# A change to a kernel

A Trainium2 kernel in raw Bass. Each change is traced through the code before it is run; then its result is given, and at the end why.

## The inputs

The reference program's inputs, by name, type and shape:

~~~text
x: float32 [8, 64, 64, 96]
L0_conv_in_proj_w: float32 [384, 96]
L0_conv_conv_w: float32 [192, 1, 3, 3]
L0_conv_conv_b: float32 [192]
L0_conv_x_proj_w: float32 [4, 38, 192]
L0_conv_dt_projs_w: float32 [4, 192, 6]
L0_conv_dt_projs_b: float32 [4, 192]
L0_conv_A_logs: float32 [768, 16]
L0_conv_Ds: float32 [768]
L0_conv_out_norm_w: float32 [192]
L0_conv_out_norm_b: float32 [192]
L0_conv_out_proj_w: float32 [96, 192]
L1_attn_Wqkv: float32 [96, 288]
L1_attn_bqkv: float32 [288]
L1_attn_Wff: float32 [96, 96]
L1_attn_bff: float32 [96]
L1_ffn_W1: float32 [384, 96]
L1_ffn_b1: float32 [384]
L1_ffn_W2: float32 [96, 384]
L1_ffn_b2: float32 [96]
~~~

## The kernel

This version passes the check below. Parts that the changes do not touch are left out, as marked.

~~~python
import concourse.bass as bass
from concourse import mybir
from contextlib import ExitStack
FP32 = mybir.dt.float32
BF16 = mybir.dt.bfloat16
FP16 = mybir.dt.float16
FP8 = mybir.dt.float8e5
ALU = mybir.AluOpType
ACT = mybir.ActivationFunctionType
ds = bass.ds
H = W = 64
L = H * W
C = 96
DI = 192
NSTATE = 16
RANK = 6
NK = 4
HEADS = 6
TILES = 3
SEG = 1024
NSEG = L // SEG
CH = 512
NCH = L // CH
SPLIT = 3
FF = 4 * C
PAD = H + 2
def at(ap, i):
    if isinstance(i, int):
        return ap[:, i]
    rest = "".join(f" d{n}" for n in range(len(ap.shape) - 2))
    if not rest:
        return ap[:, ds(i, 1)]
    names = rest.split()
    return ap[:, ds(i, 1)].rearrange(f"p o{rest} -> p (o {names[0]})" + "".join(" " + n for n in names[1:]))
# ... lines 35 to 42 left out
def phase1(nc, a, scan_in, gn, NP):
    ctx = ExitStack()
    with ctx:
# ... lines 46 to 49 left out
        ident = sb("p1_ident", [128, 128])
# ... lines 51 to 62 left out
        zeros = sb("p1_zeros", [128, SEG])
        pstat = ps("p1_pstat", [C, 2, 2])
        pproj = ps("p1_pproj", [128, 3, CH])
        pconv = ps("p1_pconv", [128, 4, CH])
        w_loaded = sem("p1_w_loaded")
        x_loaded = sem("p1_x_loaded")
# ... lines 69 to 91 left out
        def _(sp):
            for dst, src in ((w_in[:, :, :], a["w_in_x"]), (gmat[:, :], a["gmat"]), (ident[:, :], a["ident"]),
                             (taps[:, :, :], a["taps"]), (cbias[:, :], a["conv_b"])):
                sp.dma_start(dst, src).then_inc(w_loaded, 16)
            sp.sem_inc(stored0, 32)
            sp.sem_inc(stored, 48)
            with sp.Fori(0, NP) as p:
                sp.wait_ge(proj_mm, p * NJ + 1)
                for i in range(2):
                    sp.dma_start(xin[:, i, :], a["xT"][:, ds((p * 2 + i) * L, L)]).then_inc(x_loaded, 16)
                for t in range(TILES):
# ... lines 103 to 106 left out
                    sp.sem_inc(sp_tick, 1)
                    sp.wait_ge(flip_pool, q + 1)
                    for k in range(NK):
                        src = at(order[0][:, :, :], q % 2) if k == 0 else order[k][:, :]
                        dst = scan_in[ds((p * NK + k) * NSEG, NSEG), :, t, :].rearrange("s p j -> p s j")
# ... lines 112 to 120 left out
        def _(pool):
            nc.gpsimd.memset(padded[:, :, :, :], 0.0).then_inc(pad_zeroed, 1)
            nc.gpsimd.memset(zeros[:, :], 0.0).then_inc(pad_zeroed, 1)
            with pool.Fori(0, NP * TILES) as q:
                pool.wait_ge(silu_done, q * NCH + NCH + 4)
                pool.wait_ge(stored, q * 48 + 48)
                pool.sem_inc(pool_tick, 1)
                nc.gpsimd.tensor_copy(order[2][:, ::-1], at(order[0][:, :, :], q % 2)).then_inc(flip_pool, 1)
        @block.vector
        def _(dve):
            nc.vector.memset(eps[:, :], 1e-5).then_inc(diag_made, 1)
            dve.wait_ge(w_loaded, 80)
            for c in range(2):
                for tap in range(9):
                    nc.vector.tensor_scalar(diag[:, c, tap, :], ident[:, :], taps[:, c, tap:tap + 1], None,
                                            ALU.mult).then_inc(diag_made, 1)
            dve.sem_inc(proj_mm, 1)
            with dve.Fori(0, NP) as p:
                dve.wait_ge(x_loaded, p * 32 + 32)
                for i in range(2):
                    for c in range(NCH):
                        last = nc.vector.bn_stats(bst[:, i, c, :], xin[:, i, c * CH:(c + 1) * CH])
                last.then_inc(small, 1)
                dve.wait_ge(small, p * CHAIN + 1)
                dve.sem_inc(dve_tick, 1)
# ... lines 146 to 151 left out
                nc.vector.tensor_tensor(dev[:, :], mv[:, :, 0], gmean[:, :], ALU.subtract).then_inc(small, 1)
                dve.wait_ge(small, p * CHAIN + 4)
                nc.vector.tensor_tensor(dev[:, :], dev[:, :], dev[:, :], ALU.mult).then_inc(gn_done, 1)
                dve.wait_ge(gn_done, p * 3 + 1)
                nc.vector.tensor_tensor(wvar[:, :], dev[:, :], mv[:, :, 1], ALU.add).then_inc(small, 1)
                dve.wait_ge(sd_done, p + 1)
                nc.vector.reciprocal(gn[:, 0, ds(p * 2, 2)], gsd[:, :]).then_inc(gn_done, 1)
                dve.wait_ge(gn_done, p * 3 + 2)
                nc.vector.scalar_tensor_tensor(gn[:, 1, ds(p * 2, 2)], gmean[:, :], -1.0, gn[:, 0, ds(p * 2, 2)],
                                               ALU.mult, ALU.mult).then_inc(gn_done, 1)
                for t in range(TILES):
# ... lines 163 to 165 left out
                    x0 = at(order[0][:, :, :], q % 2).rearrange("p (h w) -> p w h", h=H)
# ... lines 167 to 170 left out
        def _(act):
            act.wait_ge(pad_zeroed, 1)
            act.sem_inc(proj_out, 3)
            act.sem_inc(silu_done, 4)
            with act.Fori(0, NP) as p:
# ... lines 176 to 179 left out
                for i in range(2):
                    nc.scalar.activation(xin[:, i, :], xin[:, i, :], ACT.Identity, bias=gn[:, 1, ds(p * 2 + i, 1)],
                                         scale=gn[:, 0, ds(p * 2 + i, 1)]).then_inc(normed, 1)
# ... lines 183 to 190 left out
                for j in range(NJ):
# ... lines 192 to 195 left out
                    nc.scalar.activation(at(order[0][:, :, :], (p * TILES + t) % 2)[:, c * CH:(c + 1) * CH],
# ... lines 197 to 199 left out
        def _(pe):
            pe.wait_ge(w_loaded, 80)
            pe.wait_ge(diag_made, 19)
            pe.sem_inc(conv_mm, NJ)
            with pe.Fori(0, NP) as p:
                pe.wait_ge(small, p * CHAIN + 2)
                nc.tensor.matmul(pstat[:, 0, :], gmat[:, :], mv[:, :, 0], start=True, stop=True).then_inc(stat_mm, 1)
                pe.wait_ge(small, p * CHAIN + 5)
                nc.tensor.matmul(pstat[:, 1, :], gmat[:, :], wvar[:, :], start=True, stop=True).then_inc(stat_mm, 1)
                pe.wait_ge(normed, p * 2 + 2)
                for j in range(NJ):
                    t, c = divmod(j, NCH)
                    pe.wait_ge(proj_out, p * NJ + j + 1)
                    cols = slice(c * CH, (c + 1) * CH)
                    if t < 2:
                        last = nc.tensor.matmul(pproj[:, j % 3, :], w_in[:, 0, :], xin[:, t, cols], start=True, stop=True)
                    else:
                        nc.tensor.matmul(pproj[:, j % 3, :], w_in[:, 1, :], xin[:, 0, cols], start=True, stop=False)
                        last = nc.tensor.matmul(pproj[:, j % 3, :], w_in[:, 2, :], xin[:, 1, cols], start=False, stop=True)
                    last.then_inc(proj_mm, 1)
                for j in range(NJ):
                    t, c = divmod(j, NCH)
                    if c == 0:
                        pe.wait_ge(proj_out, p * NJ + NCH * (t + 1) + 3)
                    pe.wait_ge(silu_done, p * NJ + j + 1)
                    for tap in range(9):
                        dy, dx = divmod(tap, 3)
                        last = nc.tensor.matmul(pconv[:, j % 4, :], diag[:, t // 2, tap, :],
                                                padded[:, t, 8 * c + dy:8 * c + dy + 8, dx:dx + W],
                                                start=(tap == 0), stop=(tap == 8))
                    last.then_inc(conv_mm, 1)
def phase2(nc, a, scan_in, scan_out, NP):
    NS = NP * NK * NSEG
# ... lines 233 to 240 stand in the diff
        x = sb("x", [128, 2, TILES, SEG])
        dt = sb("dt", [128, 2 * TILES, SEG])
        dtx = sb("dtx", [128, 2 * TILES, SEG])
        partsB = sb("partsB", [SPLIT * 32, 2, SEG], BF16)
        partsC = sb("partsC", [SPLIT * 32, 2, SEG], BF16)
        xdbl = sb("xdbl", [96, SEG])
        hi = sb("hi", [96, SEG], BF16)
        mid = sb("mid", [96, SEG], BF16)
        lo = sb("lo", [96, SEG], BF16)
        rest = sb("rest", [96, SEG])
        tail = sb("tail", [128, SEG])
        relu = sb("relu", [128, SEG])
        dA = sb("dA", [128, RING, SEG])
        h = sb("h", [128, RING, SEG])
        Cb = sb("Cb", [128, RING, SEG])
        prod = sb("prod", [128, RING, SEG])
        ybuf = sb("ybuf", [128, SEG])
        state = sb("state", [128, TILES * NSTATE])
        sel = sb("sel", [96, TILES, NSTATE, 128], BF16)
        ident = sb("ident", [128, 128])
        wx = sb("wx", [128, TILES, 96])
        wdt = sb("wdt", [2 * RANK, 128])
        bdt = sb("bdt", [128, NK * TILES])
        Aneg = sb("Aneg", [128, NK * TILES * NSTATE])
        bc = ps("bc", [128, 2, SEG])
        shared = ps("shared", [128, SEG])
        ysum = ps("ysum", [128, SEG])
        c_loaded = sem("c_loaded")
        a_ready = sem("a_ready")
        x_loaded = sem("x_loaded")
        wx_loaded = sem("wx_loaded")
        wdt_loaded = sem("wdt_loaded")
        parts_loaded = sem("parts_loaded")
        bc_ready = sem("bc_ready")
        shared_full = sem("shared_full")
        shared_free = sem("shared_free")
        hi_done = sem("hi_done")
        split_done = sem("split_done")
        sp_self = sem("sp_self")
        sp_done = sem("sp_done")
        dt_done = sem("dt_done")
        dtx_done = sem("dtx_done")
        exp_done = sem("exp_done")
        u_done = sem("u_done")
        scan_done = sem("scan_done")
        st_done = sem("st_done")
        st_zero = sem("st_zero")
        dve_tick = sem("dve_tick")
        p_done = sem("p_done")
        y_done = sem("y_done")
        y_evac = sem("y_evac")
        y_stored = sem("y_stored")
        block = ctx.enter_context(nc.Block())
        @block.sync
        def _(sp):
            for dst, src in ((sel[:, :, :, :], a["sel"]), (ident[:, :], a["ident"]), (bdt[:, :], a["dt_b"]),
                             (Aneg[:, :], a["A_logs"])):
                sp.dma_start(dst, src).then_inc(c_loaded, 16)
            def load_x(s, slot):
                sp.dma_start(at(x[:, :, :, :], slot), scan_in[ds(s, 1), :, :, :].rearrange("o p t j -> p (o t) j")
                             ).then_inc(x_loaded, 16)
            def order_of(s):
                return (s // NSEG) % NK
            def load_wx(s):
                sp.dma_start(wx[:, :, :], a["wx"][ds(order_of(s), 1), :, :, :].rearrange("o p t m -> p (o t) m")
                             ).then_inc(wx_loaded, 16)
            def load_wdt(q):
                sp.dma_start(wdt[:, :], a["wdt"][ds(order_of(q // TILES) * TILES + q % TILES, 1), :, :]
                             .rearrange("o p m -> (o p) m")).then_inc(wdt_loaded, 16)
            def stack_parts(slot):
                for part, src in enumerate((hi, mid, lo)):
                    for dst, row in ((partsB, 32), (partsC, 64)):
                        sp.dma_start(at(dst[32 * part:32 * part + 32, :, :], slot), src[row:row + 32, :]
                                     ).then_inc(parts_loaded, 16)
            load_x(0, 0)
            load_wx(0)
            load_wdt(0)
            sp.sem_inc(y_stored, 16)
            sp.wait_ge(x_loaded, 16)
            load_x(1, 1)
            sp.wait_ge(shared_full, 1)
            load_wx(1)
            sp.wait_ge(split_done, 3)
            stack_parts(0)
            for q in range(TILES):
                sp.wait_ge(shared_full, 2 + q)
                load_wdt(q + 1)
            sp.wait_ge(parts_loaded, 96)
            sp.wait_ge(split_done, 6)
            stack_parts(1)
            with sp.Fori(0, NS) as s:
                sp.wait_ge(dtx_done, s * TILES + TILES)
                sp.wait_ge(shared_full, s * STEP_USES + FIRST_USES)
                sp.wait_ge(x_loaded, s * 16 + 32)
                load_x(s + 2, s % 2)
# ... lines 336 to 344 stand in the diff
                stack_parts(s % 2)
            sp.wait_ge(x_loaded, 16 * (NS + 2))
            sp.wait_ge(wx_loaded, 16 * (NS + 2))
            sp.wait_ge(wdt_loaded, 16 * (NS * TILES + 4))
            sp.wait_ge(parts_loaded, 96 * (NS + 2))
# ... lines 350 to 357 stand in the diff
                        last = nc.tensor.matmul(shared[0:96, cols], wx[:, t, :], rhs,
                                                start=(t == 0), stop=(t == TILES - 1))
                last.then_inc(shared_full, 1)
            def spread_dt():
                for half in range(2):
                    cols = slice(half * CH, half * CH + CH)
                    last = nc.tensor.matmul(shared[:, cols], wdt[:, :], xdbl[0:2 * RANK, cols], start=True, stop=True)
                last.then_inc(shared_full, 1)
            def broadcast(parts, out, q, n):
                kind, slot = q % TILES, (q // TILES) % 2
                for half in range(2):
                    cols = slice(half * CH, half * CH + CH)
# ... lines 370 to 380 stand in the diff
                spread_dt()
            pe.wait_ge(wx_loaded, 32)
            pe.wait_ge(x_loaded, 32)
            pe.wait_ge(shared_free, 1 + TILES)
            project(1)
            pe.wait_ge(parts_loaded, 96)
            for n in range(LEAD):
# ... lines 388 to 443 stand in the diff
                                     ACT.Exp, scale=Aneg[:, ds(col, 1)]).then_inc(exp_done, 1)
            def take_c(n):
                nc.scalar.activation(Cb[:, n % RING, :], shared[:, :], ACT.Copy).then_inc(shared_free, 1)
            act.wait_ge(shared_full, 1)
            take_projection()
            act.wait_ge(shared_free, 1)
            nc.scalar.activation(hi[:, :], xdbl[:, :], ACT.Copy).then_inc(hi_done, 1)
            for q in range(TILES):
                act.wait_ge(shared_full, 2 + q)
# ... lines 453 to 458 stand in the diff
            act.wait_ge(shared_free, 2 + TILES)
            act.wait_ge(parts_loaded, 96)
            nc.scalar.activation(hi[:, :], xdbl[:, :], ACT.Copy).then_inc(hi_done, 1)
            act.wait_ge(dt_done, 1)
            for n in range(LEAD):
# ... lines 464 to 503 stand in the diff
                dve.wait_ge(st_zero, order + 1)
                dve.sem_inc(dve_tick, 1)
                with dve.Fori(0, NSEG) as seg:
                    with dve.Fori(0, TILES) as t:
                        q = (order * NSEG + seg) * TILES + t
                        dve.wait_ge(dtx_done, q + 1)
                        for n in range(NSTATE):
                            dve.wait_ge(bc_ready, q * NSTATE + (n + 1))
                            nc.vector.tensor_tensor(bc[:, n % 2, :], bc[:, n % 2, :],
                                                    at(dtx[:, :, :], q % (2 * TILES)),
                                                    ALU.mult).then_inc(u_done, 1)
                            dve.wait_ge(exp_done, q * NSTATE + (n + 1))
                            dve.wait_ge(p_done, q * NSTATE + (n - 3 + HP))
                            dve.wait_ge(st_done, q * (NSTATE // 2) + (n // 2 - 1 + HS))
                            dve.wait_ge(u_done, q * NSTATE + (n + 1))
                            nc.vector.tensor_tensor_scan(h[:, n % RING, :], dA[:, n % RING, :], bc[:, n % 2, :],
                                                         state[:, ds(t * NSTATE + n, 1)],
                                                         ALU.mult, ALU.add).then_inc(scan_done, 1)
            dve.wait_ge(p_done, NS * TILES * NSTATE + HP)
            dve.wait_ge(st_done, NS * TILES * NSTATE // 2 + HS)
            dve.sem_inc(scan_done, 1)
# ... lines 525 to 566 stand in the diff
        sb, ps, sem = memory(nc, ctx)
        y = [sb(f"p3_y{k}", [128, L]) for k in range(NK)]
        xc = sb("p3_xc", [128, L])
        acc = sb("p3_acc", [128, TILES, L])
        x = sb("p3_x", [C, 2, L])
        Ds = sb("p3_Ds", [128, TILES, NK])
        Dsum = sb("p3_Dsum", [128, TILES])
        w_z = sb("p3_w_z", [C, 3, 128])
        wo = sb("p3_wo", [128, TILES, C])
        norm = sb("p3_norm", [128, 2, TILES])
        meanw = sb("p3_meanw", [128, TILES, 2])
        spread = sb("p3_spread", [2, TILES, 128])
        eps = sb("p3_eps", [2, 1])
        mrow = sb("p3_mrow", [2, CH])
        sdrow = sb("p3_sdrow", [2, CH])
        rrow = sb("p3_rrow", [2, CH])
        d = sb("p3_d", [128, TILES, CH])
        sq = sb("p3_sq", [128, TILES, CH])
        gate = sb("p3_gate", [128, TILES, CH])
        xn = sb("p3_xn", [C, 2, CH])
        xo = sb("p3_xo", [C, 2, CH])
        pwide = ps("p3_pwide", [128, TILES, CH])
        pz = ps("p3_pz", [128, 2, CH])
        pout = ps("p3_pout", [C, 2, CH])
        prow = ps("p3_prow", [2, CH])
        w_loaded = sem("p3_w_loaded")
        y_loaded = sem("p3_y_loaded")
        x_loaded = sem("p3_x_loaded")
# ... lines 595 to 616 left out
        cols = lambda c: ds(c * CH, CH)
        @block.sync
        def _(sp):
# ... lines 620 to 622 left out
            sp.sem_inc(stored, 16)
            with sp.Fori(0, NP) as p:
                sp.wait_ge(xo_done, p * NCH + 1)
                for i in range(2):
                    sp.dma_start(x[:, i, :], a["xT"][:, ds((p * 2 + i) * L, L)]).then_inc(x_loaded, 16)
                for t in range(TILES):
                    sp.wait_ge(acc_step, (p * TILES + t) * 3 + 1)
                    for dst, src in ((xc, (scan_in, 0)), (y[0], (scan_out, 0)), (y[3], (scan_out, 3)),
                                     (y[1], (scan_out, 1)), (y[2], (scan_out, 2))):
                        from_ = src[0][ds((p * NK + src[1]) * NSEG, NSEG), :, t, :].rearrange("s p j -> p s j")
                        sp.dma_start(dst[:, :].rearrange("p (s j) -> p s j", s=NSEG), from_).then_inc(y_loaded, 16)
                with sp.Fori(0, NCH) as c:
                    sp.wait_ge(xo_done, p * NCH + c + 2)
                    for i in range(2):
                        sp.dma_start(x1T[:, ds((p * 2 + i) * L + c * CH, CH)], xo[:, i, :]).then_inc(stored, 16)
            sp.wait_ge(stored, 32 * NP * NCH + 16)
        @block.gpsimd
        def _(pool):
            with pool.Fori(0, NP) as p:
                with pool.Fori(0, TILES) as t:
                    q = p * TILES + t
                    pool.wait_ge(y_loaded, q * 80 + 80)
                    nc.gpsimd.tensor_tensor(y[1][:, :], y[1][:, :], y[3][:, ::-1], ALU.add).then_inc(pair_sum, 1)
                with pool.Fori(0, NCH) as c:
# ... lines 647 to 649 left out
                    nc.gpsimd.tensor_tensor(gate[:, :, :], gate[:, :, :], sq[:, :, :], ALU.mult).then_inc(g_done, 1)
        @block.vector
        def _(dve):
            nc.vector.memset(eps[:, :], 1e-5).then_inc(setup, 1)
            dve.wait_ge(w_loaded, 96)
            nc.vector.tensor_reduce(Dsum[:, :], Ds[:, :, :], mybir.AxisListType.X, ALU.add).then_inc(setup, 1)
            dve.wait_ge(setup, 2)
            dve.sem_inc(xo_done, 1)
            dve.sem_inc(acc_step, 1)
            with dve.Fori(0, NP) as p:
                with dve.Fori(0, TILES) as t:
                    q = p * TILES + t
                    dve.wait_ge(y_loaded, q * 80 + 80)
                    s = at(acc[:, :, :], t)
                    nc.vector.scalar_tensor_tensor(s, xc[:, :], Dsum[:, ds(t, 1)], y[0][:, :], ALU.mult, ALU.add
                                                   ).then_inc(acc_step, 1)
                    dve.wait_ge(acc_step, q * 3 + 2)
                    nc.vector.tensor_tensor(s, s, y[2][:, ::-1], ALU.add).then_inc(acc_step, 1)
                    dve.wait_ge(acc_step, q * 3 + 3)
                    dve.wait_ge(pair_sum, q + 1)
                    nc.vector.tensor_tensor(s.rearrange("p (h w) -> p h w", h=H), s.rearrange("p (h w) -> p h w", h=H),
                                            y[1][:, :].rearrange("p (w h) -> p h w", w=W), ALU.add).then_inc(acc_step, 1)
                with dve.Fori(0, NCH) as c:
# ... lines 673 to 675 left out
                    nc.vector.tensor_tensor(d[:, :, :], acc[:, :, cols(c)], pwide[:, :, :], ALU.subtract).then_inc(d_done, 1)
# ... lines 677 to 680 left out
                    nc.vector.tensor_tensor(d[:, :, :], d[:, :, :], pwide[:, :, :], ALU.mult).then_inc(dn_done, 1)
                    dve.wait_ge(out_mm, g + 1)
                    dve.wait_ge(x_loaded, p * 32 + 32)
                    dve.wait_ge(stored, g * 32 + 16)
                    nc.vector.tensor_tensor(xo[:, :, :], x[:, :, cols(c)], pout[:, :, :], ALU.add).then_inc(xo_done, 1)
        @block.scalar
        def _(act):
            act.wait_ge(setup, 1)
            with act.Fori(0, NP) as p:
                act.wait_ge(x_loaded, p * 32 + 32)
                with act.Fori(0, NCH) as c:
                    g = p * NCH + c
                    for i in range(2):
                        nc.scalar.activation(xn[:, i, :], x[:, i, cols(c)], ACT.Identity, bias=gn[:, 1, ds(p * 2 + i, 1)],
                                             scale=gn[:, 0, ds(p * 2 + i, 1)]).then_inc(xn_done, 1)
                    act.wait_ge(row_mm, g * 2 + 1)
                    nc.scalar.activation(mrow[:, :], prow[:, :], ACT.Copy).then_inc(mrow_done, 1)
# ... lines 698 to 709 left out
        def _(pe):
            pe.wait_ge(w_loaded, 96)
            with pe.Fori(0, NP) as p:
                pe.wait_ge(acc_step, p * 9 + 10)
                pe.sem_inc(pe_tick, 1)
                with pe.Fori(0, NCH) as c:
                    g = p * NCH + c
                    for t in range(TILES):
                        last = nc.tensor.matmul(prow[:, :], meanw[:, t, :], acc[:, t, cols(c)], start=(t == 0), stop=(t == 2))
# ... lines 719 to 743 left out
def phase4(nc, a, x1T, gram, rstd, NG):
    PERI = NCH
    ctx = ExitStack()
    with ctx:
        sb, ps, sem = memory(nc, ctx)
        ident = sb("p4_ident", [128, 128])
        eps = sb("p4_eps", [128, 1])
        xt = sb("p4_xt", [C, 2, CH])
# ... lines 752 to 755 left out
        ptok = ps("p4_ptok", [128, 2, CH])
        pgram = ps("p4_pgram", [C + 1, CH])
        w_loaded = sem("p4_w_loaded")
        setup = sem("p4_setup")
        x_loaded = sem("p4_x_loaded")
# ... lines 761 to 769 left out
        def _(sp):
            sp.dma_start(ident[:, :], a["ident"]).then_inc(w_loaded, 16)
            sp.sem_inc(x_loaded, 16)
            with sp.Fori(0, NG) as g:
                sp.wait_ge(tok_mm, g + 1)
                sp.wait_ge(x_loaded, g * 16 + 16)
                sp.dma_start(at(xt[:, :, :], g % 2), x1T[:, ds(g * CH, CH)]).then_inc(x_loaded, 16)
            sp.wait_ge(x_loaded, 16 * (NG + 1))
        @block.vector
        def _(dve):
            nc.vector.memset(eps[:, :], 1e-5).then_inc(setup, 1)
            nc.vector.memset(xh[:, :, :, C:C + 1], 1.0).then_inc(setup, 1)
            dve.sem_inc(xh_done, 2)
            with dve.Fori(0, NG) as g:
                dve.wait_ge(tok_mm, g + 3)
                tok = at(ptok[:, :, 0:4 * C], g % 2).rearrange("p (j c) -> p j c", j=4)
# ... lines 786 to 789 left out
                dve.sem_inc(dve_tick, 1)
# ... lines 791 to 794 left out
                nc.vector.reciprocal(at(rstd[:, :, :], g), sd[:, :]).then_inc(chain, 1)
                dve.wait_ge(chain, g * 3 + 3)
                dve.wait_ge(gram_mm, g + 1)
                for j in range(4):
                    last = nc.vector.tensor_scalar(at(xh[:, :, j, 0:C], g % 2), tok[:, j, :], mv[:, j, 0:1],
                                                   rstd[:, ds(g, 1), j], ALU.subtract, ALU.mult)
                last.then_inc(xh_done, 1)
        @block.scalar
        def _(act):
            act.wait_ge(setup, 1)
            act.sem_inc(gram_out, 1)
            with act.Fori(0, NG // PERI) as b:
                with act.Fori(0, PERI) as c:
# ... lines 808 to 811 left out
                nc.scalar.activation(at(gram[:, :, :], b), pgram[:, 0:C + 1], ACT.Copy).then_inc(gram_out, 1)
        @block.tensor
        def _(pe):
            pe.wait_ge(w_loaded, 16)
            pe.wait_ge(setup, 2)
            pe.sem_inc(tok_mm, 2)
            pe.sem_inc(gram_mm, 2)
            def transpose(c):
                for j in range(4):
                    last = nc.tensor.transpose(ptok[:, c % 2, j * C:(j + 1) * C], xt[:, c % 2, j::4], ident[0:C, 0:C])
# ... lines 822 to 828 left out
            with pe.Fori(0, NG // PERI) as b:
                pe.wait_ge(gram_out, b + 1)
                for c in range(PERI):
                    g = b * PERI + c
                    pe.wait_ge(x_loaded, g * 16 + 32)
# ... lines 834 to 840 left out
def phase5(nc, a, gram, att, NB):
    ctx = ExitStack()
    with ctx:
        sb, ps, sem = memory(nc, ctx)
        ident = sb("p5_ident", [128, 128])
# ... lines 846 to 854 left out
        pw = ps("p5_pw", [C + 1, CH])
# ... lines 856 to 863 left out
        def _(sp):
            for dst, src in ((ident[:, :], a["ident"]), (wq[:, :], a["wq"]), (wk[:, :], a["wk"]), (wv[:, :], a["wv"]),
# ... lines 866 to 870 left out
        def _(dve):
# ... lines 872 to 874 left out
            for b in range(NB):
                last = nc.vector.tensor_copy(att[0:C, b, 0:C], ident[0:C, 0:C])
            last.then_inc(setup, 1)
            with dve.Fori(0, NB) as b:
                dve.wait_ge(setup, b + 2)
                nc.vector.tensor_copy(one[:, :], at(gram[:, :, :], b)).then_inc(taken, 1)
# ... lines 881 to 883 left out
                nc.vector.tensor_tensor(work[0:C, 1, :], heads[:, :], pw[0:C, 0:C], ALU.mult).then_inc(out, 1)
# ... lines 885 to 889 left out
                nc.vector.tensor_tensor(at(att[C:C + 1, :, 0:C], b), work[C:C + 1, 3, :], bff[C:C + 1, :], ALU.add
                                        ).then_inc(row_out, 1)
                dve.wait_ge(mm, b * 5 + 5)
                nc.vector.tensor_copy(at(att[0:C, :, C:2 * C], b), pw[0:C, 0:C]).then_inc(out, 1)
                dve.sem_inc(setup, 1)
        @block.tensor
        def _(pe):
            pe.wait_ge(w_loaded, 128)
            with pe.Fori(0, NB) as b:
# ... lines 899 to 909 left out
def phase6(nc, a, x1T, rstd, att, out, NG):
    ctx = ExitStack()
    with ctx:
        sb, ps, sem = memory(nc, ctx)
        ident = sb("p6_ident", [128, 128])
# ... lines 915 to 925 left out
        xt = sb("p6_xt", [C + 1, 2, CH])
# ... lines 927 to 933 left out
        xq = sb("p6_xq", [C, CH], FP8)
        y16 = sb("p6_y16", [128, 3, CH], FP16)
        h16 = sb("p6_h16", [128, 3, CH], FP16)
        hq = sb("p6_hq", [128, 2, 3, CH], FP8)
# ... lines 938 to 940 left out
        patt = ps("p6_patt", [128, 2, CH])
        pxt = ps("p6_pxt", [C, CH])
        phid = ps("p6_phid", [128, 3, CH])
        pout = ps("p6_pout", [128, CH])
        w_loaded = sem("p6_w_loaded")
        setup = sem("p6_setup")
        x_loaded = sem("p6_x_loaded")
# ... lines 948 to 959 left out
        y_done = sem("p6_y_done")
# ... lines 961 to 970 left out
        def _(sp):
            for dst, src in ((ident[:, :], a["ident"]), (w1[:, :], a["w1"]), (w2[:, :, :], a["w2"]), (b1[:, :], a["b1"]),
                             (b2[:, :], a["b2"].to_broadcast([128, C]))):
                sp.dma_start(dst, src).then_inc(w_loaded, 16)
            def load(g, slot):
                sp.dma_start(xt[0:C, slot, :], x1T[:, ds(g * CH, CH)]).then_inc(x_loaded, 16)
            sp.wait_ge(setup, 1)
            sp.sem_inc(stored, 32)
            load(0, 0)
            sp.wait_ge(x_loaded, 16)
            load(1, 1)
            with sp.Fori(0, NG // 2) as i:
                for u in range(2):
                    g = i * 2 + u
                    sp.wait_ge(att_mm, g + 1)
                    sp.wait_ge(x_loaded, g * 16 + 32)
# ... lines 987 to 989 left out
                    sp.dma_start(tokens[ds(g, 1), :, :, :].rearrange("o p j c -> (o p) j c"), res[:, u, :, :]
                                 ).then_inc(stored, 16)
            sp.wait_ge(x_loaded, 16 * (NG + 2))
            sp.wait_ge(stored, 16 * (NG + 2))
        @block.gpsimd
        def _(pool):
            pool.wait_ge(setup, 10)
            pool.sem_inc(ob_done, 1)
            pool.sem_inc(res_done, 1)
            with pool.Fori(0, NG // 2) as i:
                for u in range(2):
# ... lines 1001 to 1003 left out
                    nc.gpsimd.tensor_tensor(ob16[:, :, :], o16[:, :, :], b2q[:, :, :], ALU.add).then_inc(ob_done, 1)
                    pool.wait_ge(stored, g * 16 + 16)
                    pool.wait_ge(ob_done, g + 2)
                    nc.gpsimd.tensor_tensor(res[:, u, :, :], ob16[:, :, :], at(t2[:, :, :, :], g % 4), ALU.add
                                            ).then_inc(res_done, 1)
        @block.vector
        def _(dve):
            nc.vector.memset(xt[C:C + 1, :, :], 1.0).then_inc(setup, 1)
# ... lines 1012 to 1019 left out
            def residual(g, u):
                dve.wait_ge(xb_done, g + 1)
                for j in range(4):
                    right = patt[:, j // 2, (j % 2) * 2 * C + C:(j % 2) * 2 * C + 2 * C]
                    last = nc.vector.scalar_tensor_tensor(at(t2[:, :, j, :], g % 4), right, rstd[:, ds(g % NG, 1), j],
                                                          x1b[:, j, :], ALU.mult, ALU.add)
                last.then_inc(t_done, 1)
                dve.wait_ge(t_done, g + 1)
                dve.sem_inc(dve_tick, 1)
                for j in range(4):
                    last = nc.vector.bn_stats(bst[:, j, :], at(t2[:, :, j, :], g % 4))
                last.then_inc(chain, 1)
                dve.wait_ge(chain, g * 3 + 1)
                dve.sem_inc(dve_tick, 1)
# ... lines 1034 to 1036 left out
            def normalise(g, u):
# ... lines 1038 to 1042 left out
                for j in range(4):
                    last = nc.vector.tensor_scalar(xh[:, u, j, :], at(t2[:, :, j, :], g % 4), mv[:, j, 0:1], rs[:, j:j + 1],
                                                   ALU.subtract, ALU.mult)
                last.then_inc(xh_done, 1)
            def hidden(g, u):
                dve.wait_ge(y_done, g + 1)
                for m in range(3):
                    last = nc.vector.tensor_scalar(h16[:, m, :], y16[:, m, :], b1q[:, m:m + 1], 0.0, ALU.add, ALU.max)
# ... lines 1051 to 1054 left out
                dve.sem_inc(dve_tick, 1)
# ... lines 1056 to 1061 left out
            with dve.Fori(0, NG // 2) as i:
# ... lines 1063 to 1068 left out
        def _(act):
            act.wait_ge(setup, 10)
            def split_att(g):
# ... lines 1072 to 1075 left out
                nc.scalar.activation(x1b[:, :, :].rearrange("p (k j) c -> p k j c", k=2), left, ACT.Copy).then_inc(xb_done, 1)
# ... lines 1077 to 1079 left out
            def quantise(g):
# ... lines 1081 to 1083 left out
                act.sem_inc(act_tick, 1)
                nc.scalar.activation(xq[:, :], pxt[:, :], ACT.Copy, saturate=False).then_inc(xq_done, 1)
            def hidden(g):
# ... lines 1087 to 1089 left out
                nc.scalar.activation(y16[:, :, :], phid[:, :, :], ACT.Copy).then_inc(y_done, 1)
# ... lines 1091 to 1097 left out
            with act.Fori(0, NG // 2) as i:
                for u in range(2):
# ... lines 1100 to 1103 left out
                    nc.scalar.activation(o16[:, :, :], pout[:, 0:4 * C].rearrange("p (j c) -> p j c", c=C), ACT.Copy
# ... lines 1105 to 1109 left out
        def _(pe):
            pe.wait_ge(setup, 10)
            pe.wait_ge(w_loaded, 80)
            def attend(g, u):
                pe.wait_ge(x_loaded, g * 16 + 16)
                if not (isinstance(g, int) and g < 1):
                    pe.wait_ge(t_done, g)
                for j in range(4):
                    last = nc.tensor.matmul(patt[:, j // 2, (j % 2) * 2 * C:(j % 2 + 1) * 2 * C], xt[:, u, j::4],
                                            at(att[:, :, :], (g % NG) // NCH), start=True, stop=True)
                last.then_inc(att_mm, 1)
            def transpose(g, u):
# ... lines 1122 to 1124 left out
                for j in range(4):
                    last = nc.tensor.transpose(pxt[:, j * 128:(j + 1) * 128], xh[:, u, j, :], ident[:, :])
                last.then_inc(tr_mm, 1)
            def hidden(g):
                pe.wait_ge(xq_done, g + 1)
                if not (isinstance(g, int) and g < 1):
                    pe.wait_ge(y_done, g)
                pe.sem_inc(pe_tick, 1)
# ... lines 1133 to 1139 left out
            pe.sem_inc(o_done, 1)
            with pe.Fori(0, NG // 2) as i:
                for u in range(2):
# ... lines 1143 to 1146 left out
                    pe.sem_inc(pe_tick, 1)
# ... lines 1148 to 1154 left out
def build(nc, a, out):
    B = out.shape[0]
    NP = B // 2
    NS = NP * NK * NSEG
# ... lines 1159 to 1174 left out
def kernel(**inputs):
# ... lines 1176 to 1182 left out
    def halves(w):
# ... lines 1184 to 1248 left out
~~~

## The check

Each version is built for the chip and then run in the instruction-level simulator with its race detector on. The run must end, and the outputs must be finite and agree with the reference within bounds. A version can fail by a data race, a semaphore race, a deadlock, NaN or inf, wrong values, a read of memory that it has not written, or a refusal by the build. The simulator fills memory that was never written with NaN and refuses most reads of bytes that still belong to an earlier tile.

## Change 1, to the kernel above

~~~diff
--- before.py
+++ after.py
@@ -233,8 +233,15 @@
     LEAD = 3
     RING = 4
     FIRST_USES = 2 + TILES + LEAD
-    STEP_USES = TILES * (NSTATE + 1) + 1
-    HP, HY, HE, HS = 4, 4, 1, 2
+    Z_AT = 2
+    PROJECT_AT = (4, 6)
+    DT_AT = 7
+    SPLIT_AT = (11, 13, 15)
+    STEP_USES = TILES * (NSTATE + 1) + len(PROJECT_AT)
+    HN, HP, HY, HS = 1, 4, 4, 2
+    def uses_before(s, t, n, kind, last):
+        extra = sum(1 for at_ in PROJECT_AT if at_ < n) if last else 0
+        return s * STEP_USES + t * (NSTATE + 1) + (FIRST_USES + n + (n > Z_AT) + extra + (kind != "C"))
     ctx = ExitStack()
     with ctx:
         sb, ps, sem = memory(nc, ctx)
@@ -336,9 +343,9 @@
                 load_wx(s + 2)
                 with sp.Fori(0, TILES) as t:
                     q = s * TILES + t
-                    sp.wait_ge(shared_full, s * STEP_USES + t * (NSTATE + 1) + (FIRST_USES + 4))
+                    sp.wait_ge(shared_full, uses_before(s, t, Z_AT, "z", False) + 1)
                     load_wdt(q + 4)
-                    sp.wait_ge(y_evac, q + 1 + HE)
+                    sp.wait_ge(y_evac, q + 2)
                     sp.dma_start(scan_out[ds(s, 1), :, ds(t, 1), :].rearrange("o p t j -> (o p) (t j)"), ybuf[:, :]
                                  ).then_inc(y_stored, 16)
                 sp.wait_ge(split_done, s * 3 + 9)
@@ -350,8 +357,8 @@
             sp.wait_ge(y_stored, 16 * (NS * TILES + 1))
         @block.tensor
         def _(pe):
-            def project(slot):
-                for half in range(2):
+            def project(slot, halves=(0, 1)):
+                for half in halves:
                     cols = slice(half * CH, half * CH + CH)
                     for t in range(TILES):
                         rhs = at(x[:, :, t, :], slot)[:, cols]
@@ -370,11 +377,15 @@
                     last = nc.tensor.matmul(out[:, cols], at(sel[:, :, n, :], kind), at(parts[:, :, cols], slot),
                                             start=True, stop=True)
                 return last
-            pe.sem_inc(y_done, HY)
+            pe.sem_inc(y_done, HY - 1)
             pe.wait_ge(c_loaded, 64)
             pe.wait_ge(wx_loaded, 16)
             pe.wait_ge(x_loaded, 16)
             project(0)
+            for half in range(2):
+                last = nc.tensor.matmul(ysum[:, half * CH:half * CH + CH], ident[:, :],
+                                        x[:, 0, 0, half * CH:half * CH + CH], start=True, stop=True)
+            last.then_inc(y_done, 1)
             for t in range(TILES):
                 pe.wait_ge(wdt_loaded, 16 + 16 * t)
                 pe.wait_ge(shared_free, 1 + t)
@@ -388,56 +399,65 @@
                 pe.wait_ge(shared_free, 2 + TILES + n)
                 broadcast(partsC, shared, 0, n).then_inc(shared_full, 1)
                 if n >= 2:
-                    pe.wait_ge(scan_done, n - 1)
+                    pe.wait_ge(scan_done, n - 1 + HN)
                 broadcast(partsB, bc[:, n % 2, :], 0, n).then_inc(bc_ready, 1)
+            def tile(s, t, last):
+                q = s * TILES + t
+                for n in range(NSTATE):
+                    ahead = n + LEAD
+                    qa, na = (q, ahead) if ahead < NSTATE else (q + 1, ahead - NSTATE)
+                    if ahead == NSTATE:
+                        pe.wait_ge(parts_loaded, s * 96 + 192)
+                    pe.wait_ge(shared_free, uses_before(s, t, n, "C", last))
+                    broadcast(partsC, shared, qa, na).then_inc(shared_full, 1)
+                    pe.wait_ge(scan_done, q * NSTATE + (n + 2 + HN))
+                    broadcast(partsB, bc[:, na % 2, :], qa, na).then_inc(bc_ready, 1)
+                    if n == Z_AT:
+                        pe.wait_ge(wdt_loaded, q * 16 + 64)
+                        pe.wait_ge(shared_free, uses_before(s, t, n, "z", last))
+                        spread_dt()
+                    if last and n in PROJECT_AT:
+                        pe.wait_ge(wx_loaded, s * 16 + 48)
+                        pe.wait_ge(x_loaded, s * 16 + 48)
+                        pe.wait_ge(shared_free, uses_before(s, t, n, "projection", last))
+                        project(s % 2, (PROJECT_AT.index(n),))
+                    pe.wait_ge(p_done, q * NSTATE + (n + 1 + HP))
+                    if n == 0:
+                        pe.wait_ge(y_evac, q + 1)
+                    for half in range(2):
+                        cols = slice(half * CH, half * CH + CH)
+                        y_mm = nc.tensor.matmul(ysum[:, cols], ident[:, :], prod[:, n % RING, cols],
+                                                start=(n == 0), stop=(n == NSTATE - 1))
+                    y_mm.then_inc(y_done, 1)
             with pe.Fori(0, NS) as s:
-                with pe.Fori(0, TILES) as t:
-                    q = s * TILES + t
-                    use = s * STEP_USES + t * (NSTATE + 1) + FIRST_USES
-                    for n in range(NSTATE):
-                        ahead = n + LEAD
-                        qa, na = (q, ahead) if ahead < NSTATE else (q + 1, ahead - NSTATE)
-                        if ahead == NSTATE:
-                            pe.wait_ge(parts_loaded, s * 96 + 192)
-                        pe.wait_ge(shared_free, use + (n + (n > 2)))
-                        broadcast(partsC, shared, qa, na).then_inc(shared_full, 1)
-                        pe.wait_ge(scan_done, q * NSTATE + (n + 2))
-                        broadcast(partsB, bc[:, na % 2, :], qa, na).then_inc(bc_ready, 1)
-                        if n == 2:
-                            pe.wait_ge(wdt_loaded, q * 16 + 64)
-                            pe.wait_ge(shared_free, use + 3)
-                            spread_dt()
-                        pe.wait_ge(p_done, q * NSTATE + (n + 1 + HP))
-                        if n == 0:
-                            pe.wait_ge(y_evac, q + HE)
-                        for half in range(2):
-                            cols = slice(half * CH, half * CH + CH)
-                            last = nc.tensor.matmul(ysum[:, cols], ident[:, :], prod[:, n % RING, cols],
-                                                    start=(n == 0), stop=(n == NSTATE - 1))
-                        last.then_inc(y_done, 1)
-                pe.wait_ge(wx_loaded, s * 16 + 48)
-                pe.wait_ge(x_loaded, s * 16 + 48)
-                pe.wait_ge(shared_free, s * STEP_USES + (FIRST_USES + STEP_USES - 1))
-                project(s % 2)
+                with pe.Fori(0, TILES - 1) as t:
+                    tile(s, t, False)
+                tile(s, TILES - 1, True)
         @block.scalar
         def _(act):
+            nc.scalar.preload_act_table_set("natural_log_exp_and_others")
             act.wait_ge(c_loaded, 64)
             nc.scalar.activation(Aneg[:, :], Aneg[:, :], ACT.Exp).then_inc(a_ready, 1)
             act.wait_ge(a_ready, 1)
             nc.scalar.activation(Aneg[:, :], Aneg[:, :], ACT.Copy, scale=-1.0).then_inc(a_ready, 1)
             act.wait_ge(a_ready, 2)
-            act.sem_inc(y_evac, HE)
             act.sem_inc(st_done, HS)
-            def take_projection():
-                nc.scalar.activation(xdbl[:, :], shared[0:96, :], ACT.Copy).then_inc(shared_free, 1)
+            def take_projection(cols=slice(0, SEG)):
+                nc.scalar.activation(xdbl[:, cols], shared[0:96, cols], ACT.Copy).then_inc(shared_free, 1)
             def take_z(q):
                 col = ((q // (NSEG * TILES)) % NK) * TILES + q % TILES
                 nc.scalar.activation(tail[:, :], shared[:, :], ACT.Abs, bias=bdt[:, ds(col, 1)]).then_inc(sp_self, 1)
                 nc.scalar.activation(relu[:, :], shared[:, :], ACT.Relu, bias=bdt[:, ds(col, 1)]).then_inc(shared_free, 1)
+            def tail_exp(q):
                 act.wait_ge(sp_self, q * 2 + 1)
                 nc.scalar.activation(tail[:, :], tail[:, :], ACT.Exp, scale=-1.0).then_inc(sp_self, 1)
+            def tail_ln(q):
                 act.wait_ge(sp_self, q * 2 + 2)
                 nc.scalar.activation(tail[:, :], tail[:, :], ACT.Ln, bias=1.0).then_inc(sp_done, 1)
+            def take_y(q):
+                act.wait_ge(y_done, q * NSTATE + HY)
+                act.wait_ge(y_stored, q * 16 + 16)
+                nc.scalar.activation(ybuf[:, :], ysum[:, :], ACT.Copy).then_inc(y_evac, 1)
             def decay(q, n):
                 col = ((q // (NSEG * TILES)) % NK) * (TILES * NSTATE) + (q % TILES) * NSTATE + n
                 nc.scalar.activation(dA[:, n % RING, :], at(dt[:, :, :], q % (2 * TILES)),
@@ -453,6 +473,8 @@
                 if q:
                     act.wait_ge(dt_done, q)
                 take_z(q)
+                tail_exp(q)
+                tail_ln(q)
             act.wait_ge(shared_full, 2 + TILES)
             act.wait_ge(split_done, 3)
             take_projection()
@@ -464,40 +486,51 @@
                 decay(0, n)
                 act.wait_ge(shared_full, 3 + TILES + n)
                 take_c(n)
+            def tile(s, t, last):
+                q = s * TILES + t
+                for n in range(NSTATE):
+                    ahead = n + LEAD
+                    qa, na = (q, ahead) if ahead < NSTATE else (q + 1, ahead - NSTATE)
+                    if ahead == NSTATE:
+                        act.wait_ge(dt_done, q + 2)
+                    act.wait_ge(scan_done, q * NSTATE + (n + HN))
+                    decay(qa, na)
+                    if n == 1:
+                        take_y(q)
+                    act.wait_ge(shared_full, uses_before(s, t, n, "C", last) + 1)
+                    act.wait_ge(p_done, q * NSTATE + (n + HP))
+                    take_c(na)
+                    if n % 2:
+                        act.wait_ge(scan_done, q * NSTATE + (n + 1 + HN))
+                        nc.scalar.activation(
+                            state[:, ds(t * NSTATE + (n - 1), 2)],
+                            h[:, (n - 1) % RING:(n - 1) % RING + 2, SEG - 1:SEG].rearrange("p n o -> p (n o)"),
+                            ACT.Copy).then_inc(st_done, 1)
+                    if n == Z_AT:
+                        act.wait_ge(shared_full, uses_before(s, t, n, "z", last) + 1)
+                        act.wait_ge(dt_done, q + TILES)
+                        take_z(q + TILES)
+                    if n == Z_AT + 2:
+                        tail_exp(q + TILES)
+                    if n == Z_AT + 3:
+                        tail_ln(q + TILES)
+                    if last and n in PROJECT_AT:
+                        half = PROJECT_AT.index(n)
+                        act.wait_ge(shared_full, uses_before(s, t, n, "projection", last) + 1)
+                        act.wait_ge(split_done, s * 3 + 6)
+                        take_projection(slice(half * CH, half * CH + CH))
+                    if last and n == PROJECT_AT[1] + 1:
+                        act.wait_ge(shared_free, uses_before(s, t, n, "C", last))
+                        act.wait_ge(parts_loaded, s * 96 + 192)
+                        nc.scalar.activation(hi[:, :], xdbl[:, :], ACT.Copy).then_inc(hi_done, 1)
             with act.Fori(0, NS) as s:
-                with act.Fori(0, TILES) as t:
-                    q = s * TILES + t
-                    use = s * STEP_USES + t * (NSTATE + 1) + FIRST_USES
-                    for n in range(NSTATE):
-                        ahead = n + LEAD
-                        qa, na = (q, ahead) if ahead < NSTATE else (q + 1, ahead - NSTATE)
-                        act.wait_ge(scan_done, q * NSTATE + (n + 1))
-                        if n % 2:
-                            nc.scalar.activation(
-                                state[:, ds(t * NSTATE + (n - 1), 2)],
-                                h[:, (n - 1) % RING:(n - 1) % RING + 2, SEG - 1:SEG].rearrange("p n o -> p (n o)"),
-                                ACT.Copy).then_inc(st_done, 1)
-                        if ahead == NSTATE:
-                            act.wait_ge(dt_done, q + 2)
-                        decay(qa, na)
-                        act.wait_ge(shared_full, use + (n + (n > 2) + 1))
-                        act.wait_ge(p_done, q * NSTATE + (n + HP))
-                        take_c(na)
-                        if n == 2:
-                            act.wait_ge(shared_full, use + 4)
-                            act.wait_ge(dt_done, q + TILES)
-                            take_z(q + TILES)
-                    act.wait_ge(y_done, q * NSTATE + (NSTATE + HY))
-                    act.wait_ge(y_stored, q * 16 + 16)
-                    nc.scalar.activation(ybuf[:, :], ysum[:, :], ACT.Copy).then_inc(y_evac, 1)
-                act.wait_ge(shared_full, s * STEP_USES + (FIRST_USES + STEP_USES))
-                act.wait_ge(split_done, s * 3 + 6)
-                take_projection()
-                act.wait_ge(shared_free, s * STEP_USES + (FIRST_USES + STEP_USES))
-                act.wait_ge(parts_loaded, s * 96 + 192)
-                nc.scalar.activation(hi[:, :], xdbl[:, :], ACT.Copy).then_inc(hi_done, 1)
+                with act.Fori(0, TILES - 1) as t:
+                    tile(s, t, False)
+                tile(s, TILES - 1, True)
+            take_y(NS * TILES)
         @block.vector
         def _(dve):
+            dve.sem_inc(scan_done, HN)
             with dve.Fori(0, NP * NK) as order:
                 dve.wait_ge(st_done, order * (NSEG * TILES * NSTATE // 2) + HS)
                 nc.vector.memset(state[:, :], 0.0).then_inc(st_zero, 1)
@@ -525,42 +558,55 @@
         @block.gpsimd
         def _(pool):
             pool.sem_inc(p_done, HP)
-            def split(step):
-                nc.gpsimd.tensor_tensor(mid[:, :], xdbl[:, :], hi[:, :], ALU.subtract).then_inc(split_done, 1)
-                nc.gpsimd.tensor_tensor(rest[:, :], xdbl[:, :], hi[:, :], ALU.subtract).then_inc(split_done, 1)
-                pool.wait_ge(split_done, step * 3 + 2)
-                nc.gpsimd.tensor_tensor(lo[:, :], rest[:, :], mid[:, :], ALU.subtract).then_inc(split_done, 1)
-            def make_dt(q, xs, xt):
-                slot = q % (2 * TILES)
-                nc.gpsimd.tensor_tensor(at(dt[:, :, :], slot), tail[:, :], relu[:, :], ALU.add).then_inc(dt_done, 1)
+            def split(step, parts=3):
+                if parts in (0, 3):
+                    nc.gpsimd.tensor_tensor(mid[:, :], xdbl[:, :], hi[:, :], ALU.subtract).then_inc(split_done, 1)
+                if parts in (1, 3):
+                    nc.gpsimd.tensor_tensor(rest[:, :], xdbl[:, :], hi[:, :], ALU.subtract).then_inc(split_done, 1)
+                if parts in (2, 3):
+                    pool.wait_ge(split_done, step * 3 + 2)
+                    nc.gpsimd.tensor_tensor(lo[:, :], rest[:, :], mid[:, :], ALU.subtract).then_inc(split_done, 1)
+            def make_dt(q):
+                nc.gpsimd.tensor_tensor(at(dt[:, :, :], q % (2 * TILES)), tail[:, :], relu[:, :], ALU.add
+                                        ).then_inc(dt_done, 1)
+            def make_dtx(q, xs, xt):
                 pool.wait_ge(dt_done, q + 1)
-                nc.gpsimd.tensor_tensor(at(dtx[:, :, :], slot), at(dt[:, :, :], slot),
+                nc.gpsimd.tensor_tensor(at(dtx[:, :, :], q % (2 * TILES)), at(dt[:, :, :], q % (2 * TILES)),
                                         at(x[:, :, :, :].rearrange("p s t j -> p (s t) j"), xs * TILES + xt),
                                         ALU.mult).then_inc(dtx_done, 1)
             pool.wait_ge(hi_done, 1)
             split(0)
             for q in range(TILES):
                 pool.wait_ge(sp_done, q + 1)
-                make_dt(q, 0, q)
+                make_dt(q)
+                make_dtx(q, 0, q)
             pool.wait_ge(parts_loaded, 96)
             pool.wait_ge(hi_done, 2)
             split(1)
+            def tile(s, t, last):
+                q = s * TILES + t
+                for n in range(NSTATE):
+                    pool.wait_ge(exp_done, q * NSTATE + (n + 2))
+                    pool.wait_ge(y_done, q * NSTATE + (n - 3 + HY))
+                    pool.wait_ge(scan_done, q * NSTATE + (n + 1 + HN))
+                    nc.gpsimd.tensor_tensor(prod[:, n % RING, :], h[:, n % RING, :], Cb[:, n % RING, :],
+                                            ALU.mult).then_inc(p_done, 1)
+                    if n == DT_AT:
+                        pool.wait_ge(sp_done, q + (TILES + 1))
+                        make_dt(q + TILES)
+                    if n == DT_AT + 2:
+                        pool.wait_ge(x_loaded, s * 16 + 32)
+                        make_dtx(q + TILES, (s + 1) % 2, t)
+                    if last and n in SPLIT_AT:
+                        part = SPLIT_AT.index(n)
+                        if part == 0:
+                            pool.wait_ge(parts_loaded, s * 96 + 192)
+                            pool.wait_ge(hi_done, s + 3)
+                        split(s + 2, part)
             with pool.Fori(0, NS) as s:
-                with pool.Fori(0, TILES) as t:
-                    q = s * TILES + t
-                    for n in range(NSTATE):
-                        pool.wait_ge(exp_done, q * NSTATE + (n + 2))
-                        pool.wait_ge(y_done, q * NSTATE + (n - 3 + HY))
-                        pool.wait_ge(scan_done, q * NSTATE + (n + 1))
-                        nc.gpsimd.tensor_tensor(prod[:, n % RING, :], h[:, n % RING, :], Cb[:, n % RING, :],
-                                                ALU.mult).then_inc(p_done, 1)
-                        if n == 6:
-                            pool.wait_ge(x_loaded, s * 16 + 32)
-                            pool.wait_ge(sp_done, q + (TILES + 1))
-                            make_dt(q + TILES, (s + 1) % 2, t)
-                pool.wait_ge(parts_loaded, s * 96 + 192)
-                pool.wait_ge(hi_done, s + 3)
-                split(s + 2)
+                with pool.Fori(0, TILES - 1) as t:
+                    tile(s, t, False)
+                tile(s, TILES - 1, True)
 def phase3(nc, a, scan_in, scan_out, x1T, gn, NP):
     ctx = ExitStack()
     with ctx:
~~~

### Trace

1. Hunks in the diff's order, all in `phase2`.
   - Constants: `STEP_USES` grows and `uses_before` numbers the uses of PSUM `shared`. `HE` goes and `HN` arrives.
   - SP: the `load_wdt` threshold is rewritten, and the store waits `y_evac >= q + 2`.
   - PE prologue: `project` takes halves. `y_done` is seeded with `HY - 1`, and a dummy `ysum` matmul pair increments it once.
   - PE loop: `tile()` places projections at n = 4 and 6 of the last tile, and `scan_done` thresholds gain `HN`.
   - ACT prologue: a table preload is added, the `y_evac` seed is removed, and `take_z` is split in three. `take_y` is new.
   - ACT loop: `decay` comes earlier, the state copy comes later, `take_y(q)` runs at n = 1, and a final `take_y(NS * TILES)` is added.
   - DVE: seeds `scan_done` with `HN`.
   - Pool: `make_dt` and `make_dtx` are separated, and the split is spread over n = 11, 13, 15.

2. Does the `shared` numbering fit? The prologue uses it for project(0), three `spread_dt`, project(1) and three C broadcasts, 8 in all, which is `FIRST_USES`. At s=0, t=0, C at n=0 gives 8. z at n=2 gives 8+2+1 = 11, after three C uses. C at n=3 gives 12. In the last tile the offset is 34: projection at n=4 gives 34+8+4+1+1 = 48, after five C uses and z (34+8+6). Projection at n=6 gives 34+8+6+1+1+1 = 51, after seven C, z and one projection (34+8+9). C at n=15 gives 34+8+15+1+2 = 60, the last use number is 61, and 8 + 53 = 61 is the next step's base. The numbering closes.

3. Are the SP loads safe? `load_wdt(q + 4)` waits `uses_before(...) + 1` = 12 at q=0, the completion of `spread_dt` for tile 3, which read `wdt` load 3. `load_wx(s + 2)` waits `shared_full >= s*53 + 8`, and both halves of project(s+1) lie below that count. The dummy reads `x[:, 0, 0, ...]`; `load_x(2, 0)` waits `shared_full >= 8`, counted on later PE matmuls, and the Trainium skill's TensorE page (Matmul & The Clock Gate) states that matmuls complete in program order.

4. Does the dummy read written bytes? `pe.wait_ge(c_loaded, 64)` covers `ident`, and `x_loaded >= 16` covers slot 0. It is an fp32 matmul into each 512-column half of `ysum`, one bank each, with `start=True`. `y_done` becomes 3 + 1 = 4 = `HY`. The first ACT read waits `y_done >= 0*16 + 4`, so this value is finite and ordered.

5. The ring buffers, with seed `HN` = 1. At q=0, n=0, ACT waits `scan_done >= 1`, met by the seed, and `decay(0, 3)` writes dA slot 3, never used. At n=1 it waits 2, so scan 0 has finished before slot 0 is rewritten. PE waits `scan_done >= n + 3`: at n=0 two scans have finished, so `bc[:, 1]`, which scan 1 read, may take broadcast 3. At n=15 the threshold is 18, so seventeen scans are complete, including the next tile's first, which is already supplied. Cb slot 3 at n=0 is first use; at n=1 `p_done >= 5` means product 0 is done before slot 0 is overwritten.

6. The state copy at odd n waits `scan_done >= q*16 + n + 2`, so scan n is complete. DVE at n=4 waits `st_done >= 4//2 - 1 + 2 = 3`, the seed of 2 plus the copy of h slots 0 and 1, before slot 0 is overwritten. The order holds. Pool's `scan_done >= n + 2` is likewise scan n.

7. dt and tail: `take_z(3)` at q=0, n=2 waits `dt_done >= 3`, so the third `make_dt` has read `tail` and `relu`. Exp waits `sp_self >= 7`, Ln waits 8, and Pool at n=7 waits `sp_done >= 4`. dtx at n=9 waits `dt_done >= 4`. Nothing is uncovered here.

8. Does the new `y_evac` count match its consumers? The line `act.sem_inc(y_evac, HE)` is gone, so the only increments come from `take_y`, one each. `take_y(0)` empties the dummy and `take_y(q)` empties tile q-1. PE at n=0 waits `y_evac >= q + 1`: tile 0 needs 1, from `take_y(0)`. ACT reaches that at n=1, needing use 9 of `shared` at n=0 and scan 0, both of which PE and DVE supply before PE's own `y_evac` wait. Tile 0 therefore starts.

9. Does `y_stored` agree with that shift by one? SP seeds it with `sp.sem_inc(y_stored, 16)`, and each store adds 16. `take_y` has `act.wait_ge(y_stored, q * 16 + 16)`. For q=0 the threshold is 16, met by the seed. For q=1 it is 32, so one store must have completed. The first store is SP's at s=0, t=0, behind `sp.wait_ge(y_evac, q + 2)` = 2. `y_evac` is 1 after `take_y(0)`, and 2 comes only from `take_y(1)`, which is the instruction behind the wait for 32.

10. Could another increment break this? The dummy's evacuation has no store: SP's prologue holds only loads and the 16 seed. The final count `16 * (NS * TILES + 1)` agrees with one seed and NS*3 stores. Before the change the seed of 1 in `y_evac` made store 0 wait for the first evacuation, whose threshold was 16. Now store 0 waits for the second, whose threshold is 32. Before `take_y(q)`, only q-1 stores can have happened, giving 16 + 16(q-1) = 16q, always 16 short for q >= 1.

11. Where each engine stands: ACT is at q=1, n=1 on `y_stored >= 32`. SP is at `y_evac >= 2`. PE, in tile 1 at n=0, also waits `y_evac >= 2`. DVE and Pool run a few steps more on ring contents and then stop on broadcasts, exps or `y_done`.

12. Remaining places, briefly. The halved `take_projection` waits `split_done >= s*3 + 6`, so `xdbl` is free before it is rewritten; `hi` waits for both halves through `shared_free` at C of n=7. Pool's split waits `parts_loaded >= s*96 + 192` and `hi_done >= s + 3`. These belong to t=2, which the machine does not reach. The table preload moves no data that a printed tile holds; whether the builder accepts it is not shown.

13. Weighing: no unordered access appears in tile 0. The circle of steps 9 and 10 is independent of timing, since both thresholds are fixed and each semaphore has one source. The forecast is a stop in the second tile of the first step of phase 2, before any y is stored.

Verdict before the run: it deadlocks (chance of passing: 3 in 100).

### Result

The version deadlocked.

~~~text
DeadlockException: Deadlock detected!
simulate(): machine quiescent with 15 timeline(s) still parked — deadlock:
  Core 0: ACT waits for SP, SP waits for ACT.
  The program has branches, so an instruction said to be still to come may never run.
  Core 0: ACT is stuck at I-2337 (Activation, kernel.py:460): y_stored (Sem145) is 16 and must be >= 32. SP I-1387 (DMACopy, kernel.py:349) would add 16, but comes 1 instruction after I-5411, where SP is stuck.
  Core 0: SP is stuck at I-5411 (FusedRegOps, just before kernel.py:349): y_evac (Sem144) is 1 and must be >= 2. ACT I-2337 (Activation, kernel.py:460) adds 1 on each pass of its loop, and ACT is stuck in that loop at I-2337; 2 more instructions would add to it.
  Core 0: PE is stuck at I-1550 (Matmult, kernel.py:429): y_evac (Sem144) is 1 and must be >= 2. ACT I-2337 (Activation, kernel.py:460) adds 1 on each pass of its loop, and ACT is stuck in that loop at I-2337; 2 more instructions would add to it.
  Core 0: DVE is stuck at I-3152 (TensorTensor, kernel.py:545): bc_ready (Sem127) is 20 and must be >= 21. PE I-1543 (Matmult, kernel.py:377) adds 1 on each pass of its loop, an
~~~

## Trying a fix

Steps 9 and 10 found this fault: `y_stored` is 16 where `take_y(1)` needs 32, and `y_evac` is 1 where SP needs 2. The dummy evacuation has no store, so the seed must be 32 and the final wait one unit of 16 higher.

~~~diff
--- before.py
+++ after.py
@@ -323,5 +323,5 @@
             load_wx(0)
             load_wdt(0)
-            sp.sem_inc(y_stored, 16)
+            sp.sem_inc(y_stored, 32)
             sp.wait_ge(x_loaded, 16)
             load_x(1, 1)
@@ -355,5 +355,5 @@
             sp.wait_ge(wdt_loaded, 16 * (NS * TILES + 4))
             sp.wait_ge(parts_loaded, 96 * (NS + 2))
-            sp.wait_ge(y_stored, 16 * (NS * TILES + 1))
+            sp.wait_ge(y_stored, 16 * (NS * TILES + 2))
         @block.tensor
         def _(pe):
~~~

With a seed of 32, `take_y(1)` passes without a store, and `take_y(q)` for q >= 2 waits for exactly q-1 stores, so `ybuf` is overwritten only after its store has landed. The final wait counts the seed and all NS*TILES stores. The first `take_y` may pass at 32 although it asks for 16, which is harmless. The main risk is a second fault in the last tile, where the halved projection and spread split have not yet run; their counts close on paper. Chance of passing: 85 in 100.

The patched version passed the check.

The run confirms the repair: the patched version passed, in the simulator and not on a chip, and the last tile's halved projection and spread split ran too. The patch cures the fault, because the extra 16 stands for the store that the dummy evacuation lacks, while `take_y(q)` for q >= 2 still waits for the store that read `ybuf`. It gives up no part of the change. The two changed lines were not tested apart.

## Why change 1 failed

The rule, from the code and the message, is that a wait may not need, directly or through another engine's wait, an increment queued behind it. In the old code `act.sem_inc(y_evac, HE)` stood in for the dummy evacuation, so store 0 followed a real first evacuation that the seed of `y_stored` already let through. A chip would hang as well (not run): the Trainium skill's page on debugging hangs names unsatisfiable semaphore waits as a cause.

The trace in hindsight. The forecast was right. Steps 8 to 10 decided it and hold, and step 11 placed ACT, SP and PE as the message does.

Step 12 left open whether the builder accepts the table preload; the failing version was built and ran, and the patched version keeps the preload. The pass of the patched version also supports the `shared` numbering of step 2 and the last tile's waits in step 12, in the simulator only.

To carry over. When a seeded count is replaced by a real dummy pass that the consumer never stores, recompute the first two thresholds of both semaphores in the producer and consumer loop, because the return semaphore needs a credit for the store that never happens, or the waits on it need thresholds lower by that amount.
